# A change to a kernel

A Trainium2 kernel in raw Bass. Each change is traced through the code before it is run; then its result is given, and at the end why.

## The inputs

From the reference program:

~~~python
kernel_name = 'mk_xattn_seq_d2_seqx_r4_23e115'
~~~

The reference program's inputs, by name, type and shape:

~~~text
x: float32 [4, 512, 512]
ctx_1024: float32 [4, 1024, 256]
pos_1xS: int32 [1, 512]
mask_BxS_ik0: int32 [4, 512]
L0_xattn_W_mem: float32 [512, 256]
L0_xattn_W_gate: float32 [512, 1024]
L0_xattn_b_gate: float32 [512]
L0_xattn_norm_w: float32 [512]
L1_xattn_ln_in_w: float32 [512]
L1_xattn_ln_post_attn_w: float32 [512]
L1_xattn_ln_post_cross_w: float32 [512]
L1_xattn_v_qkv: float32 [512, 1536]
L1_xattn_l_qkv: float32 [512, 1536]
L1_xattn_v_dense: float32 [512, 512]
L1_xattn_l_dense: float32 [512, 512]
L1_xattn_cq_w: float32 [512, 256]
L1_xattn_ckv_w: float32 [256, 512]
L1_xattn_cdense_w: float32 [256, 512]
L1_xattn_v_gate: float32 [512, 1376]
L1_xattn_v_up: float32 [512, 1376]
L1_xattn_v_down: float32 [1376, 512]
L1_xattn_l_gate: float32 [512, 1376]
L1_xattn_l_up: float32 [512, 1376]
L1_xattn_l_down: float32 [1376, 512]
~~~

## The kernel

This version passes the check below. Parts that the changes do not touch are left out, as marked.

~~~python
from contextlib import ExitStack
import concourse.bass as bass
from concourse import mybir
F32 = mybir.dt.float32
F32R = mybir.dt.float32r
BF16 = mybir.dt.bfloat16
I32 = mybir.dt.int32
ALU = mybir.AluOpType
ACT = mybir.ActivationFunctionType
AX = mybir.AxisListType
P = 128
BANK = 512
EPS = 1e-6
class Lane:
    def __init__(self, engine, sem):
        self.engine, self.sem, self.count, self.passed = engine, sem, 0, {}
    def wait(self, *after):
        for sem, value in marks(after):
# ... lines 19 to 21 left out
    def do(self, emit, *after):
        self.wait(*after)
        self.count += 1
        emit(self.engine).then_inc(self.sem, 1)
        return (self.sem, self.count)
    def dma(self, port, out, in_, *after):
        self.wait(*after)
        port.count += 16
        self.engine.dma_start(out, in_).then_inc(port.sem, 16)
        return (port.sem, port.count)
# ... lines 32 to 42 left out
class Slot:
    def __init__(self, view, port=None):
        self.view, self.port, self.freed = view, port, []
class Ring:
    def __init__(self, slots):
        self.slots, self.next = slots, 0
    def take(self):
        slot = self.slots[self.next % len(self.slots)]
        self.next += 1
        return slot
    def skip_to_multiple(self, n):
        self.next = -(-self.next // n) * n
def f32(ap):
    return ap.bitcast(F32)
# ... lines 57 to 61 left out
def gemm(out, passes):
    def emit(e):
        for i, (lhsT, rhs) in enumerate(passes):
            last = e.matmul(out, lhsT, rhs, start=(i == 0), stop=(i == len(passes) - 1))
        return last
    return emit
def xattn_block(nc, dims, ins, const, out):
    B, T, D, E, M, NH, I = (dims[k] for k in ("B", "T", "D", "E", "M", "NH", "I"))
    HD, CC = D // NH, E
    CHD = CC // NH
    DT, TT, ET, MT = D // P, T // P, E // P, M // P
    assert T == BANK and D == BANK and M == 2 * BANK and HD == 32 and CHD == 16
    GH = P // HD
    L0_SCALE, SELF_SCALE, CROSS_SCALE = D ** -0.5, HD ** -0.5, CHD ** -0.5
    top = ExitStack()
    def sem(name):
        return top.enter_context(nc.semaphore(name))
# ... lines 79 to 82 left out
    sp = Lane(nc.sync, sem("sp_done"))
    all_ports = []
    def on_pool(emit, *after):
        return pool.do(emit, *after, (pool.sem, pool.count) if pool.count else None)
    def port(name):
        all_ports.append(Port(sem(name)))
        return all_ports[-1]
    def alloc(ctx, name, shape, dt=F32):
        return ctx.enter_context(nc.sbuf_tensor(name, shape, dt))
    def ring(ctx, name, n, shape, dt=F32, dma=False):
        return Ring([Slot(alloc(ctx, f"{name}{i}", shape, dt), port(f"{name}{i}_dma") if dma else None)
                     for i in range(n)])
    def pair(ctx, name, shape):
        return alloc(ctx, name + "_hi", shape, F32R), alloc(ctx, name + "_lo", shape, F32R)
# ... lines 97 to 104 left out
    def split(src, hi, lo, *after, copier=None):
        if copier is None:
            m_hi = act.do(lambda e: e.activation(hi, src, ACT.Copy), *after)
        else:
            m_hi = copier(hi, src, *after)
        m_lo = dve.do(lambda e: e.tensor_tensor(lo, src, f32(hi), ALU.subtract), *after, m_hi)
        return [m_hi, m_lo]
    hT = alloc(top, "hT", [P, B, DT, T])
# ... lines 113 to 121 left out
    VEXP, LEXP = 0, 1
    c_port = port("const_dma")
    for dst, src in ((ident[:, :], const["ident"]), (mean_w[:, :], const["mean_w"]),
# ... lines 125 to 129 left out
        consts = sp.dma(c_port, dst, src)
    eps_set = dve.do(lambda e: e.memset(eps_col[:, :], EPS))
    self_qk = nc.dram_tensor("self_qk", [B, 2, DT, 2, P, T], F32, kind="Internal").ap()
    self_v = nc.dram_tensor("self_v", [B, TT, P, D], F32, kind="Internal").ap()
    cross_k = nc.dram_tensor("cross_k", [B, ET, 2, P, M], F32, kind="Internal").ap()
    cross_v = nc.dram_tensor("cross_v", [B, MT, P, CC], F32, kind="Internal").ap()
    cross_q = nc.dram_tensor("cross_q", [B, ET, 2, P, T], F32, kind="Internal").ap()
    def norm_buffers(ctx, name, n=1, squares=2):
        return {"sq": ring(ctx, name + "_sq", squares, [P, T]), "rstd": ring(ctx, name + "_rstd", n, [P, T])}
    def square_sum(src, buf, *after):
        total = buf["rstd"].take()
        for t in range(DT):
            dst = buf["sq"].take() if t else total
            m = act.do(lambda e: e.activation(dst.view[:, :], src[:, t, :], ACT.Square), *after, dst.freed)
            if t == 0:
                added = m
            else:
                added = dve.do(lambda e: e.tensor_tensor(total.view[:, :], total.view[:, :], dst.view[:, :],
                                                         ALU.add), m, added)
                dst.freed = [added]
        return total, added
    def norm_rstd(total, ready, banks):
        bank = banks.take()
        m = pe.do(gemm(bank.view, [(mean_w[:, :], total.view[:, :])]), ready, bank.freed, consts)
        m = act.do(lambda e: e.activation(total.view[:, :], bank.view, ACT.Sqrt, bias=eps_col[:, 0:1]), m, eps_set)
        bank.freed = [m]
        return total, dve.do(lambda e: e.reciprocal(total.view[:, :], total.view[:, :]), m)
    def scaled(dst, src, norm, t, r, *after):
# ... lines 158 to 163 stand in the diff
            s = staging.take()
            rows, src = source(i)
            m = sp.dma(s.port, s.view[0:rows, 0:width], src, s.freed)
            raw = s.view[0:rows, 0:width]
            ms = split(raw, w[0][0:rows, i, 0:width], w[1][0:rows, i, 0:width], m)
            s.freed = ms
            out.append(ms)
        return out
    def pick(dst, mask, kl, ml, kv, mv, *after):
        m = act.do(lambda e: e.activation(dst, kl.view, ACT.Copy), ml, *after)
        kl.freed = [m]
        m = dve.do(lambda e: e.copy_predicated(dst, mask.bitcast(mybir.dt.uint16), kv.view), m, mv)
        kv.freed = [m]
        return m
    def bank_ring(first, n, width=1):
        return Ring([Slot(psum[:, first + i * width:first + (i + 1) * width, :] if width > 1 else psum[:, first + i, :])
# ... lines 180 to 182 left out
    every = slice(None)
    until_b = top.enter_context(ExitStack())
    cos = alloc(until_b, "cos", [P, T])
    sin = alloc(until_b, "sin", [P, T])
    turn_r = alloc(until_b, "turn_r", [P, P], F32R)
    is_v_row = alloc(until_b, "is_v_row", [P, B * TT, 1], BF16)
    with ExitStack() as ph:
        wm = pair(ph, "wm", [P, DT, E])
        wmT = pair(ph, "wmT", [P, ET, D])
        wgT = pair(ph, "wgT", [P, DT, D])
        wc = pair(ph, "wc", [P, ET, D])
        ckv = pair(ph, "ckv", [P, ET, 2 * CC])
        banks = bank_ring(0, 8)
        def load_x(b):
            h_ready[b] = sp.dma(port(f"x{b}_dma"), hT[:, b, :, :], ins["xT"][b].rearrange("(t p) n -> p t n", p=P))
        load_x(0)
        with ExitStack() as setup:
# ... lines 200 to 225 left out
            m1 = dve.do(lambda e: e.memset(picked[:, VEXP, :, T - 1:T], 0.0))
            m2 = dve.do(lambda e: e.tensor_tensor(picked[:, VEXP, :, 0:T - 1], types_f[:, :, 0:T - 1],
# ... lines 228 to 233 left out
            cols = ins["mask_cols"].rearrange("p (b t) -> p b t", b=B)
# ... lines 235 to 238 left out
            m1 = dve.do(lambda e: e.tensor_scalar(f1[:, :, :], this[:, :, :], 1.0, None, ALU.is_equal), ma)
            m2 = dve.do(lambda e: e.tensor_scalar(f2[:, :, :], following[:, :, :], 1.0, None, ALU.is_equal), mb, mc)
# ... lines 241 to 272 left out
        probs = ring(ph, "probs", 1, [P, M])
# ... lines 274 to 280 left out
        ready = {}
# ... lines 282 to 284 left out
        def take_memT(b):
            ready["memT"] = []
            for f in range(ET):
                for half in range(2):
                    s = mem_in.take()
                    cols = slice(half * T, (half + 1) * T)
# ... lines 291 to 293 left out
        def take_mem(b):
            ready["mem"] = []
            for quarter in range(4):
                s = mem_in.take()
                tiles = slice(quarter * MT // 4, (quarter + 1) * MT // 4)
                src = ins["ctx"][b].rearrange("(t p) e -> p t e", p=P)[:, tiles, :]
# ... lines 300 to 310 left out
        def cross_keys(b, i, half):
            cols = slice(half * BANK, (half + 1) * BANK)
# ... lines 313 to 327 left out
        def scores(qt):
            banks.skip_to_multiple(2)
            at = banks.next % 8
# ... lines 331 to 336 left out
            st, p = stat.take(), probs.take()
# ... lines 338 to 348 left out
        def turn_probs(qt, p, ready_p):
            out = []
            for half in range(2):
                k = banks.take()
                def emit(e):
                    for j in range(4):
                        at = (4 * half + j) * P
                        last = e.transpose(k.view[:, j * P:(j + 1) * P], p.view[:, at:at + P], ident[:, :])
                    return last
                turned = pe.do(emit, ready_p, k.freed)
                dst = slice(4 * half, 4 * half + 4), slice(qt * P, (qt + 1) * P)
# ... lines 360 to 369 left out
        for b in range(B):
# ... lines 371 to 393 left out
            for i in range(ET):
                k = banks.take()
                m = pe.do(gemm(k.view, products([(T_(mem, every, t, slice(i * P, i * P + P)),
                                                  T_(probsT, every, t, every)) for t in range(MT)])),
                          ready["mem"], free["probsT_in"], k.freed)
                k.freed = split(k.view, qT[0][:, i, :], qT[1][:, i, :], m, scored)
                a_ready += [k.freed]
            free["probsT"] = free["mem"] = [m]
            for f in range(DT):
                fcols = slice(f * P, (f + 1) * P)
                kz, kc = banks.take(), banks.take()
# ... lines 405 to 409 left out
                m = dve.do(lambda e: e.tensor_tensor(g.view[:, :], kz.view, zx[:, f, :], ALU.add),
                           mz, ready["zx"], g.freed)
# ... lines 412 to 417 left out
                h_ready[b] = dve.do(lambda e: e.tensor_tensor(hT[:, b, f, :], hT[:, b, f, :], g.view[:, :],
                                                              ALU.add), m, h_ready[b])
                g.freed = [h_ready[b]]
            free["qT"] = [mc]
            def finish_norm(b, total, m):
                r, m = norm_rstd(total, m, banks)
                for f in range(DT):
                    h_ready[b] = scaled(hT[:, b, f, :], hT[:, b, f, :], 0, f, r, m)
                r.freed = [h_ready[b]]
            rms = (b, *square_sum(hT[:, b, :, :], nb, h_ready[b]))
        finish_norm(*rms)
        barrier()
    with ExitStack() as ph:
        W3 = 3 * D
        wv = pair(ph, "wv_qkv", [P, DT, W3])
        wl = pair(ph, "wl_qkv", [P, DT, W3])
# ... lines 434 to 440 stand in the diff
        prod = ring(ph, "prod", 1, [P, T])
        qk_out = Ring([Slot(pair(ph, f"qk{i}", [P, T]), port(f"qk{i}_dma")) for i in range(2)])
        v_out = ring(ph, "sv_out", 1, [P, D], dma=True)
        w_ready = {}
        def load_part(part):
            cols = slice(part * D, (part + 1) * D)
            for x, w, name in ((LEXP, wl, "l_qkv"), (VEXP, wv, "v_qkv")):
                w_ready[x, part] = []
                for t in range(DT):
                    s = staging.take()
                    m = sp.dma(s.port, s.view[:, :], ins[name][t * P:(t + 1) * P, cols], s.freed)
                    s.freed = split(s.view[:, :], w[0][:, t, cols], w[1][:, t, cols], m)
                    w_ready[x, part] += [s.freed]
# ... lines 454 to 466 stand in the diff
            for expert, w in ((LEXP, wl), (VEXP, wv)):
                k = banks.take()
                pairs = [(T_(w, every, t, wcols), T_(x.view, every, t, xcols)) for t in range(DT)]
                m = pe.do(gemm(k.view, products([(c, a) for a, c in pairs] if rows else pairs)),
                          x.ready, w_ready[expert, part], k.freed)
                out.append((k, m))
            return out
        def rotate(b, part, f, s, hl, ms):
            kr = banks.take()
            mr = pe.do(gemm(kr.view, [(turn_r[:, :], hl.view[1][:, :]), (turn_r[:, :], hl.view[0][:, :])]),
                       ms, kr.freed)
            hl.freed = [mr]
            p = prod.take()
            m1 = dve.do(lambda e: e.tensor_tensor(s.view[:, :], s.view[:, :], cos[:, :], ALU.mult), ms)
            m2 = dve.do(lambda e: e.tensor_tensor(p.view[:, :], kr.view, sin[:, :], ALU.mult), mr, p.freed)
            kr.freed = [m2]
            m = on_pool(lambda e: e.tensor_tensor(s.view[:, :], s.view[:, :], p.view[:, :], ALU.add), m1, m2)
            p.freed = [m]
            o = qk_out.take()
            s.freed = split(s.view[:, :], o.view[0][:, :], o.view[1][:, :], m, o.freed)
            sp.dma(o.port, self_qk[b, part, f, 0, :, :], f32(o.view[0][:, :]), s.freed)
            o.freed = [sp.dma(o.port, self_qk[b, part, f, 1, :, :], f32(o.view[1][:, :]))]
# ... lines 489 to 491 left out
        for b in range(B):
            for i in range(2 * DT):
                part, f = divmod(i, DT)
                (kl, ml), (kv, mv) = expert_banks(x, slice(part * D + f * P, part * D + (f + 1) * P), every, part,
# ... lines 496 to 498 left out
                s = raw.take()
                m = pick(s.view[:, :], picked[:, VEXP, b, :], kl, ml, kv, mv, s.freed)
                hl = raw_hl.take()
                turning = (b, part, f, s, hl, split(s.view[:, :], hl.view[0][:, :], hl.view[1][:, :], m, hl.freed))
                if b == 0 and i in (1, 4):
                    load_part(1 + i // 4)
                if b + 1 < B and i == 4:
                    following_x = normed(b + 1)
            for t in range(TT):
                (kl, ml), (kv, mv) = expert_banks(x, slice(2 * D, W3), slice(t * P, (t + 1) * P), 2, True)
                if t == 0:
                    rotate(*turning)
                    turning = None
                s = v_out.take()
                mask = is_v_row[:, b * TT + t, :].to_broadcast([P, D])
                m = pick(s.view[:, :], mask, kl, ml, kv, mv, s.freed)
                s.freed = [sp.dma(s.port, self_v[b, t, :, :], s.view[:, :], m)]
            x.freed = [mv]
            x = following_x
# ... lines 518 to 526 stand in the diff
            st = stage[g]
            h, c = divmod(unit, chunks)
            s = score_sets.take()
            m = pe.do(set_views["row"](s, st, h, row_blocks[c]), st["loaded"], s.freed)
            s.freed = [dve.do(lambda e: e.tensor_reduce(
                st["max"].view[:, h * TT + col:h * TT + col + 1], view, AX.X, ALU.max), m, st["max"].freed)
                for col, view in set_views["maxima"](s, row_blocks[c])]
            st["maxed"] += s.freed
        def maxima_to_rows(g):
            st = stage[g]
            k = misc.take()
            n = G * TT
            m = pe.do(lambda e: e.transpose(k.view[0:n, 0:P], st["max"].view[:, 0:n], ident[:, :]),
                      st["maxed"], k.freed)
            st["max"].freed = [m]
            neg = bufs["neg"].take()
            m1 = dve.do(lambda e: e.tensor_scalar(neg.view[0][0:n, :], k.view[0:n, 0:P], -1.0, None, ALU.mult),
                        m, neg.freed)
            m2 = dve.do(lambda e: e.scalar_tensor_tensor(out=neg.view[1][0:n, :], in0=k.view[0:n, 0:P], scalar=-1.0,
                                                         in1=f32(neg.view[0][0:n, :]), op0=ALU.mult,
                                                         op1=ALU.subtract), m1)
            k.freed = [m1, m2]
            for part in range(2):
                row = f32(st["q"].view[neg_rows + part:neg_rows + part + 1, :, :]).rearrange(
                    "o h (t n) -> o (h t) n", n=P)
                st["neg_in"] = sp.dma(neg.port, row, f32(neg.view[part][0:n, :]), m1, m2)
            neg.freed = [st["neg_in"]]
        def exps(g, unit):
            st = stage[g]
            h, c = divmod(unit, chunks)
# ... lines 557 to 567 stand in the diff
            first = h % heads_per_out == 0 and c == 0
            last = h % heads_per_out == heads_per_out - 1 and c == chunks - 1
            if first:
                st["acc"] = accs.take()
# ... lines 572 to 597 stand in the diff
                yield
            m = dve.do(lambda e: e.tensor_tensor(ctx.view[:, :], ctx.view[:, :], sums.view[:, :], ALU.mult), ms)
            sums.freed = [m]
            yield from finish(n, ctx, m)
        def start(g):
# ... lines 603 to 610 stand in the diff
            turning, due = due, []
            while rows_done < min(groups * units, rows_by(n)):
                rows_of(*divmod(rows_done, units))
                rows_done += 1
                if rows_done % units == 0:
                    (due if rows_done > n + units else turning).append(rows_done // units - 1)
# ... lines 617 to 622 stand in the diff
                done, at, *operands = waiting.pop(0)
                m = values(done, at, *operands)
                if at == units - 1:
                    stage[done]["v_done"](m)
                for tasks in (side, closing):
                    for task in tasks[:1]:
                        if next(task, "over") == "over":
                            tasks.remove(task)
        drain(closing)
        drain(side)
    def drain(tasks):
        while tasks:
            for _ in tasks.pop(0):
                pass
    def stack(ctx, name, width, n_rows):
        return alloc(ctx, name, [n_rows, 4, width], F32R)
    with ExitStack() as ph:
        NEG = 3 * HD
        wdv, wdl = pair(ph, "wdv", [P, DT, D]), pair(ph, "wdl", [P, DT, D])
        q_ring = Ring([Slot(stack(ph, f"sq{i}", T, P)) for i in range(3)])
        k_ring = Ring([Slot(stack(ph, f"sk{i}", T, P)) for i in range(3)])
        for r_, n_ in ((q_ring, "sq"), (k_ring, "sk")):
            for i, s in enumerate(r_.slots):
                s.ports = [port(f"{n_}{i}_{j}_dma") for j in range(3)]
        VW = 2 * HD
        VEND = TT * NH * VW
        v_ring = ring(ph, "sv", 2, [P, VEND + VW])
        v_rows = ring(ph, "sv_rows", 1, [P, D], dma=True)
        bufs = {"max": ring(ph, "smax", 3, [P, 4 * TT]),
                "neg": Ring([Slot(pair(ph, f"sneg{i}", [4 * TT, P]), port(f"sneg{i}_dma")) for i in range(2)]),
                "probs": ring(ph, "sprobs", 3, [P, 1280]),
                "sums": ring(ph, "ssums", 2, [P, T]), "ctx": ring(ph, "sctx", 2, [P, T])}
        xs = pair(ph, "cx", [P, DT, T])
        xe = ring(ph, "cxe", 2, [P, T], dma=True)
        for s in k_ring.slots:
# ... lines 658 to 660 left out
        for vs in v_ring.slots:
# ... lines 662 to 667 left out
        state = {}
        def load_group(g):
            b, f = divmod(g, DT)
            q, k = q_ring.take(), k_ring.take()
            ms = []
            for s, part, order in ((q, 0, (0, 1, 0)), (k, 1, (0, 0, 1))):
                for j, hl in enumerate(order):
                    src = self_qk[b, part, f, hl, :, :].rearrange("(h r) t -> r h t", h=GH)
                    ms.append(sp.dma(s.ports[j], f32(s.view[j * HD:(j + 1) * HD, :, :]), src, s.freed))
            def v_lhs(h, t):
                head = f * GH + h
                at = (t * NH + head) * VW
                return vs.view[:, at:at + P]
            def v_done(m):
                if f == DT - 1:
                    vs.freed = [m]
            vs, v_ready = values_of(b, f)
            return {"q": q, "k": k, "loaded": ms, "v_lhs": v_lhs, "v_ready": v_ready, "v_done": v_done}
        def values_of(b, f):
            if f == 0:
                vs = v_ring.take()
                vms = []
                for t in range(TT):
                    r_ = v_rows.take()
                    m = sp.dma(r_.port, r_.view[:, :], self_v[b, t, :, :], r_.freed)
                    dst = vs.view[:, t * NH * VW:(t + 1) * NH * VW].rearrange("p (h w) -> p h w", w=VW)[:, :, 0:HD]
                    src = r_.view[:, :].rearrange("p (h w) -> p h w", w=HD)
                    vms.append(on_pool(lambda e, dst=dst, src=src: e.tensor_copy(dst, src), m, vs.freed))
                    r_.freed = vms[-1:]
                state["v"] = vs, vms
            return state["v"]
        def flat(s):
            return s.view.rearrange("p a n -> p (a n)")
        def row_scores(s, st, h, blocks):
            def emit(e):
                for i in blocks:
                    n = P * (i + 1)
                    at = at_of[n]
# ... lines 706 to 708 left out
                    last = e.matmul(o[:, at + n - P:at + n], ident16[:, :], causal[:, 0, :], start=False, stop=True,
                                    skip_group_check=True)
                return last
            return emit
        def col_scores(s, st, h, blocks):
            def emit(e):
                for j in blocks:
                    n = T - P * j
                    at = at_of[n]
# ... lines 718 to 720 left out
                    last = e.matmul(o[:, at:at + P], ident16[:, :], causal[:, 1, :], start=False, stop=True,
                                    skip_group_check=True)
# ... lines 723 to 728 left out
        def pv_blocks(blocks):
            return [(j, slice(j * P, T), slice(at_of[T - j * P], at_of[T - j * P] + T - j * P)) for j in blocks]
        xs_free, xs_ready, side = [], {}, []
        def finish(n, ctx, m):
            b, f = divmod(n, DT)
            yield
            if f == 0:
                drain(side)
            ctx.freed = split(ctx.view[:, :], xs[0][:, f, :], xs[1][:, f, :], m, xs_free)
            xs_ready.setdefault(b, []).append(ctx.freed)
            if f == DT - 1:
                side.append(dense(b))
        def dense(b):
            for f in range(DT):
                yield
                both = []
                for w, w_ready in ((wdl, wdl_ready), (wdv, wdv_ready)):
                    k = outs.take()
                    pairs = [(T_(w, every, t, slice(f * P, (f + 1) * P)), T_(xs, every, t, every)) for t in range(DT)]
                    both.append((k, pe.do(gemm(k.view, products(pairs)), xs_ready[b], w_ready, k.freed)))
# ... lines 749 to 751 left out
                h_ready[b] = dve.do(lambda e: e.tensor_tensor(hT[:, b, f, :], hT[:, b, f, :], s.view[:, :], ALU.add),
                                    m, h_ready[b])
                s.freed = [h_ready[b]]
            xs_free[:] = [mv]
        attention(B * DT, GH, sets, outs, outs, bufs, load_group, [range(TT)], [range(TT)],
                  SELF_SCALE, views, NEG, pv_blocks, 1, finish, side, lag=2, group_slots=3,
                  rows_by=lambda n: n + GH + 3)
        barrier()
    with ExitStack() as ph:
        wcq = pair(ph, "wcq", [P, DT, CC])
        staging = ring(ph, "cq_stage", 4, [P, CC], dma=True)
        nb = norm_buffers(ph, "n2", n=B)
        tmp = ring(ph, "cn_tmp", 2, [P, T])
        cns = Ring([Slot(pair(ph, f"cn{i}", [P, DT, T])) for i in range(2)])
        q_out = Ring([Slot(pair(ph, f"cq{i}", [P, T]), port(f"cq{i}_dma")) for i in range(2)])
# ... lines 767 to 781 stand in the diff
                                                  T_(cn.view, every, t, every)) for t in range(DT)])),
                          ms, wcq_ready, k.freed)
                s = q_out.take()
                k.freed = split(k.view, s.view[0][:, :], s.view[1][:, :], m, s.freed)
                sp.dma(s.port, cross_q[b, i, 0, :, :], f32(s.view[0][:, :]), k.freed)
                s.freed = [sp.dma(s.port, cross_q[b, i, 1, :, :], f32(s.view[1][:, :]))]
            cn.freed = [m]
        barrier()
    with ExitStack() as ph:
        NEG = 4 * CHD + 32
        wcd = pair(ph, "wcd", [P, ET, D])
        q_ring = Ring([Slot(stack(ph, f"xq{i}", T, P)) for i in range(2)])
        k_ring = Ring([Slot(stack(ph, f"xk{i}", M, P)) for i in range(2)])
# ... lines 795 to 820 stand in the diff
        GPT = P // (4 * CHD)
        state = {}
        def load_group(g):
            b, i = divmod(g, NH // 4)
            f, part0 = i // GPT, (i % GPT) * 4 * CHD
            q, k = q_ring.take(), k_ring.take()
            ms = []
            for s, dram, order in ((q, cross_q, (0, 1, 0, 1)), (k, cross_k, (0, 0, 1, 1))):
# ... lines 829 to 857 stand in the diff
                for half in range(2):
                    last = e.matmul(s.view[:, half, :], st["q"].view[0:NEG, h, i * P:(i + 1) * P],
                                    st["k"].view[0:NEG, h, half * BANK:(half + 1) * BANK], start=True, stop=True)
                return last
            return emit
        def col_scores(s, st, h, blocks):
            def emit(e):
                for n, j in enumerate(blocks):
                    last = e.matmul(s.view[:, n, :], st["k"].view[0:NEG + 2, h, j * P:(j + 1) * P],
                                    st["q"].view[0:NEG + 2, h, :], start=True, stop=True)
                return last
            return emit
        views = {"row": row_scores, "col": col_scores,
                 "maxima": lambda s, blocks: [(blocks[0], s.view.rearrange("p a n -> p (a n)"))],
                 "used": lambda s: s.view.rearrange("p a n -> p (a n)")}
        def pv_blocks(blocks):
            return [(j, slice(0, T), slice(n * BANK, (n + 1) * BANK)) for n, j in enumerate(blocks)]
        side, cs_free, cs_ready = [], [], {}
        def finish(n, ctx, m):
            b, f = divmod(n, ET)
            yield
            if f == 0:
                drain(side)
            ctx.freed = split(ctx.view[:, :], cs[0][:, f, :], cs[1][:, f, :], m, cs_free)
            cs_ready.setdefault(b, []).append(ctx.freed)
            if f == ET - 1:
                side.append(dense(b))
        def dense(b):
            for f in range(DT):
                yield
                k = outs.take()
                m = pe.do(gemm(k.view, products([(T_(wcd, every, t, slice(f * P, f * P + P)), T_(cs, every, t, every))
                                                 for t in range(ET)])), cs_ready[b], wcd_ready, k.freed)
                h_ready[b] = dve.do(lambda e: e.tensor_tensor(hT[:, b, f, :], hT[:, b, f, :], k.view, ALU.add),
                                    m, h_ready[b])
                k.freed = [h_ready[b]]
            cs_free[:] = [m]
        def rows_by(n):
            g, unit = divmod(n, 4 * TT)
# ... lines 897 to 903 stand in the diff
        xn = pair(ph, "mn", [P, B * DT, T])
        tmp = ring(ph, "mtmp", 2, [P, T])
        nb = norm_buffers(ph, "n3", 1)
        up_w = Ring([Slot(pair(ph, f"up_w{i}", [P, 4 * DT, P])) for i in range(2)])
        down_w = Ring([Slot(pair(ph, f"down_w{i}", [P, 2, D])) for i in range(2)])
        up_stage = ring(ph, "up_stage", 2, [P, DT, P], dma=True)
        down_stage = ring(ph, "down_stage", 1, [P, D], dma=True)
        act_buf = ring(ph, "silu", 2, [P, T])
        hid = Ring([Slot([pair(ph, f"hid{i}_{x}", [P, T]) for x in "vl"]) for i in range(2)])
# ... lines 913 to 928 stand in the diff
            ums, dms = [], []
            for j, name in enumerate(("v_gate", "v_up", "l_gate", "l_up")):
                s = up_stage.take()
                m = sp.dma(s.port, s.view[:, :, 0:n],
                           ins[name].rearrange("(t p) i -> p t i", p=P)[:, :, i * P:i * P + n], s.freed)
                s.freed = split(s.view[:, :, 0:n], u.view[0][:, j * DT:(j + 1) * DT, 0:n],
                                u.view[1][:, j * DT:(j + 1) * DT, 0:n], m, u.freed)
                ums += [s.freed]
            for x, name in enumerate(("v_down", "l_down")):
                s = down_stage.take()
                m = sp.dma(s.port, s.view[0:n, :], ins[name][i * P:i * P + n, :], s.freed)
                s.freed = split(s.view[0:n, :], d.view[0][0:n, x, :], d.view[1][0:n, x, :], m, d.freed)
                dms += [s.freed]
            return n, u, d, ums, dms
        def hidden(b, tile):
            n, u, d, ums, dms = tile
            hd = hid.take()
            ready = []
            for x in (VEXP, LEXP):
                kg, ku = gu_banks.take(), gu_banks.take()
                done = []
                for j, k in ((2 * x, kg), (2 * x + 1, ku)):
                    done.append(pe.do(gemm(k.view[0:n, :], products(
                        [(T_(u.view, every, j * DT + t, slice(0, n)), T_(xn, every, b * DT + t, every))
                         for t in range(DT)])), xn_ready[b], ums, k.freed))
# ... lines 954 to 962 left out
                a.freed = split(a.view[0:n, :], hd.view[x][0][0:n, :], hd.view[x][1][0:n, :], m, hd.freed)
                ready += [a.freed]
            u.freed = done
            return hd, ready
        def down(b, tile, hd, ready):
            n, u, d, ums, dms = tile
            for f in range(DT):
                k = o_banks.take()
                m = pe.do(gemm(k.view, products(
                    [((d.view[0][0:n, x, f * P:(f + 1) * P], d.view[1][0:n, x, f * P:(f + 1) * P]),
                      (hd.view[x][0][0:n, :], hd.view[x][1][0:n, :])) for x in (VEXP, LEXP)])),
                    ready, dms, k.freed)
                h_ready[b] = dve.do(lambda e, f=f, k=k, b=b: e.tensor_tensor(hT[:, b, f, :], hT[:, b, f, :], k.view,
                                                                             ALU.add), m, h_ready[b])
                k.freed = [h_ready[b]]
            hd.freed = [m]
            d.freed = [m]
        def write_out(b):
# ... lines 981 to 990 stand in the diff
                        write_out(pend[0])
                pend = now
                if b == 1 and i + 1 < IT:
                    following = load_tile(i + 1)
            tile = following
        down(*pend)
        write_out(B - 1)
        sp.wait(stores)
    top.close()
_NAMES = {"ctx": "ctx_1024", "pos": "pos_1xS", "mask": "mask_BxS_ik0"}
_NAMES.update({n: "L0_xattn_" + n for n in ("W_mem", "W_gate", "b_gate", "norm_w")})
# ... lines 1002 to 1005 left out
def constants(T, D, NH):
    import numpy as np
    HD = D // NH
# ... lines 1009 to 1016 left out
    at = np.arange(P)
    low = np.where(at[None, :] > at[:, None], -1e38, 0.0)
    return {
        "ident": np.eye(P, dtype=np.float32), "mean_w": np.full((P, P), 1.0 / D, np.float32),
        "causal": np.stack([low, low.T], axis=1).astype(np.float32),
        "rope": rope, "turn": turn,
        "row_no": (np.arange(T // P)[None, :] * P + at[:, None]).astype(np.float32),
    }
def kernel(**inputs):
# ... lines 1026 to 1038 left out
    B, D, T = arrays["xT"].shape
    M, E = arrays["ctx"].shape[1:]
    dims = dict(B=B, T=T, D=D, E=E, M=M, NH=16, I=arrays["v_gate"].shape[1])
    for views, of, suffix in ((ins, dict(arrays), "_dram"), (const, constants(T, D, dims["NH"]), "_const")):
        for name, a in of.items():
            arrays.pop(name, None)
            arrays[name + suffix] = a
            views[name] = nc.dram_tensor(name + suffix, a.shape, mybir.dt.from_np(a.dtype),
# ... lines 1047 to 1051 left out
~~~

## The check

Each version is built for the chip and then run in the instruction-level simulator with its race detector on. The run must end, and the outputs must be finite and agree with the reference within bounds. A version can fail by a data race, a semaphore race, a deadlock, NaN or inf, wrong values, a read of memory that it has not written, or a refusal by the build. The simulator fills memory that was never written with NaN and refuses most reads of bytes that still belong to an earlier tile.

## Change 1, to the kernel above

~~~diff
--- before.py
+++ after.py
@@ -158,6 +158,21 @@
         return dve.do(lambda e: e.scalar_tensor_tensor(out=dst, in0=src, scalar=norm_ws[:, norm, t:t + 1],
                                                        in1=r.view[:, :], op0=ALU.mult, op1=ALU.mult),
                       *after, consts)
+    def normalised(jobs, tmp, r, rm):
+        out, pending = [], []
+        def low(s, lo, hi, m, m_hi):
+            s.freed = [dve.do(lambda e: e.tensor_tensor(lo, s.view[:, :], f32(hi), ALU.subtract), m, m_hi)]
+            out.append([m_hi, s.freed])
+        for src, norm, t, hi, lo, after in jobs:
+            s = tmp.take()
+            m = scaled(s.view[:, :], src, norm, t, r, rm, s.freed)
+            m_hi = act.do(lambda e: e.activation(hi, s.view[:, :], ACT.Copy), m, after)
+            pending.append((s, lo, hi, [m, after], m_hi))
+            r.freed = [m]
+            if len(pending) > 1:
+                low(*pending.pop(0))
+        low(*pending.pop(0))
+        return out
     def load_split(w, n, source, staging, width):
         out = []
         for i in range(n):
@@ -434,7 +449,7 @@
         staging = ring(ph, "qkv_stage", 2, [P, D], dma=True)
         banks = bank_ring(0, 8)
         xs = Ring([Slot(pair(ph, f"xn{i}", [P, DT, T])) for i in range(2)])
-        tmp = ring(ph, "xn_tmp", 1, [P, T])
+        tmp = ring(ph, "xn_tmp", 2, [P, T])
         nb = norm_buffers(ph, "n1", squares=1)
         raw = ring(ph, "raw", 2, [P, T])
         raw_hl = Ring([Slot(pair(ph, "raw_hl", [P, T]))])
@@ -454,13 +469,8 @@
         def normed(b):
             r, rm = norm_rstd(*square_sum(hT[:, b, :, :], nb, h_ready[b]), banks)
             x = xs.take()
-            x.ready = []
-            for t in range(DT):
-                s = tmp.take()
-                m = scaled(s.view[:, :], hT[:, b, t, :], 1, t, r, rm, s.freed)
-                s.freed = split(s.view[:, :], x.view[0][:, t, :], x.view[1][:, t, :], m, x.freed)
-                x.ready += [s.freed]
-            r.freed = [m]
+            x.ready = normalised([(hT[:, b, t, :], 1, t, x.view[0][:, t, :], x.view[1][:, t, :], x.freed)
+                                  for t in range(DT)], tmp, r, rm)
             return x
         def expert_banks(x, wcols, xcols, part, rows):
             out = []
@@ -518,9 +528,11 @@
         barrier()
     until_b.close()
     def attention(groups, G, score_sets, accs, misc, bufs, load_group, row_blocks, col_blocks, scale,
-                  set_views, neg_rows, pv_blocks, heads_per_out, finish, side, lag, group_slots, rows_by):
+                  set_views, neg_rows, pv_blocks, heads_per_out, finish, side, lag, group_slots, rows_by,
+                  split_probs=None):
         stage = {}
         closing = []
+        unsplit = []
         chunks = len(col_blocks)
         units = G * chunks
         def rows_of(g, unit):
@@ -557,11 +569,26 @@
             s = score_sets.take()
             m = pe.do(set_views["col"](s, st, h, col_blocks[c]), st["neg_in"], s.freed)
             p = bufs["probs"].take()
+            ready = []
+            if split_probs:
+                hl = bufs["probs_hl"].take()
+                ready = [act.do(lambda e: e.activation(hl.view[0][:, :], set_views["used"](s), ACT.Exp, scale=scale),
+                                m, hl.freed)]
             s.freed = [act.do(lambda e: e.activation(p.view[:, :], set_views["used"](s), ACT.Exp, scale=scale),
                               m, p.freed)]
             if unit == units - 1:
                 st["q"].freed = st["k"].freed = [m]
+            if split_probs:
+                unsplit.append((p, hl, ready, s.freed))
+                return hl, ready
             return p, s.freed
+        def low_probs(p, hl, ready, exped):
+            parts = []
+            for cols, put in ((slice(0, split_probs), dve.do), (slice(split_probs, None), on_pool)):
+                parts.append(put(lambda e: e.tensor_tensor(hl.view[1][:, cols], p.view[:, cols],
+                                                           f32(hl.view[0][:, cols]), ALU.subtract), ready, exped))
+            p.freed = parts
+            ready.extend(parts)
         def values(g, unit, p, ready):
             st = stage[g]
             h, c = divmod(unit, chunks)
@@ -572,26 +599,39 @@
             acc = st["acc"]
             parts = list(pv_blocks(col_blocks[c]))
             def emit(e):
+                whole = p.view[::-1] if split_probs else [p.view]
                 for n, (block, cols, pcols) in enumerate(parts):
-                    x = e.matmul(acc.view[:, cols], st["v_lhs"](h, block), p.view[:, pcols],
-                                 start=first and n == 0, stop=last and n == len(parts) - 1, skip_group_check=True)
+                    for part, probs in enumerate(whole):
+                        x = e.matmul(acc.view[:, cols], st["v_lhs"](h, block), probs[:, pcols],
+                                     start=first and n == part == 0,
+                                     stop=last and n == len(parts) - 1 and part == len(whole) - 1,
+                                     skip_group_check=True)
                 return x
             m = pe.do(emit, ready, st["v_ready"], acc.freed if first else None)
             p.freed = [m]
             if last:
+                at = 64 if split_probs else 32
                 n = (g * G + h) // heads_per_out
                 rows = slice(32 * (n % 4), 32 * (n % 4) + 32)
                 if n % 4 == 0:
-                    stage["o"] = bufs["ctx"].take(), bufs["sums"].take(), []
-                ctx, sums, ms = stage["o"]
+                    low = bufs["low"].take() if split_probs else None
+                    stage["o"] = bufs["ctx"].take(), bufs["sums"].take(), low, []
+                ctx, sums, low, ms = stage["o"]
                 m1 = act.do(lambda e: e.activation(ctx.view[rows, :], acc.view[0:32, :], ACT.Copy), m, ctx.freed)
-                m2 = dve.do(lambda e: e.tensor_copy(sums.view[rows, :], acc.view[32:64, :]), m, sums.freed)
+                m2 = dve.do(lambda e: e.tensor_copy(sums.view[rows, :], acc.view[at:at + 32, :]), m, sums.freed)
                 acc.freed = [m1, m2]
-                ms += [m1, m2]
+                if low:
+                    acc.freed += [act.do(lambda e: e.activation(low.view[rows, :], acc.view[32:64, :], ACT.Copy),
+                                         m, low.freed)]
+                ms += acc.freed
                 if n % 4 == 3:
-                    closing.append(close(n // 4, ctx, sums, ms))
+                    closing.append(close(n // 4, ctx, sums, low, ms))
             return m
-        def close(n, ctx, sums, ms):
+        def close(n, ctx, sums, low, ms):
+            if low:
+                yield
+                ms = [dve.do(lambda e: e.tensor_tensor(ctx.view[:, :], ctx.view[:, :], low.view[:, :], ALU.add), ms)]
+                low.freed = ms
             for half in range(2):
                 cols = slice(half * T // 2, (half + 1) * T // 2)
                 ms = [dve.do(lambda e: e.reciprocal(sums.view[:, cols], sums.view[:, cols]), ms)]
@@ -603,8 +643,11 @@
             stage[g] = load_group(g)
             stage[g]["max"] = bufs["max"].take()
             stage[g]["maxed"] = []
+            if "spread" in stage[g]:
+                closing.append(stage[g]["spread"])
         for g in range(min(groups, group_slots)):
             start(g)
+        drain(closing)
         rows_done, due, waiting = 0, [], []
         for n in range(groups * units):
             g, unit = divmod(n, units)
@@ -617,6 +660,8 @@
             for ready_group in turning:
                 maxima_to_rows(ready_group)
             waiting.append((g, unit, *exps(g, unit)))
+            while len(unsplit) > (n < groups * units - 1):
+                low_probs(*unsplit.pop(0))
             if unit == units - 1 and g + group_slots < groups:
                 start(g + group_slots)
             while len(waiting) > lag or (waiting and n == groups * units - 1):
@@ -767,15 +812,11 @@
         banks = bank_ring(0, 8)
         wcq_ready = load_split(wcq, DT, lambda i: (P, ins["cq_w"][i * P:(i + 1) * P, :]), staging, CC)
         sums = [square_sum(hT[:, b, :, :], nb, h_ready[b]) for b in range(B)]
+        rstds = [norm_rstd(*sums[b], banks) for b in range(B)]
         for b in range(B):
-            r, rm = norm_rstd(*sums[b], banks)
             cn = cns.take()
-            ms = []
-            for t in range(DT):
-                s = tmp.take()
-                m = scaled(s.view[:, :], hT[:, b, t, :], 2, t, r, rm, s.freed)
-                s.freed = split(s.view[:, :], cn.view[0][:, t, :], cn.view[1][:, t, :], m, cn.freed)
-                ms += [s.freed]
+            ms = normalised([(hT[:, b, t, :], 2, t, cn.view[0][:, t, :], cn.view[1][:, t, :], cn.freed)
+                             for t in range(DT)], tmp, *rstds[b])
             for i in range(ET):
                 k = banks.take()
                 m = pe.do(gemm(k.view, products([(T_(wcq, every, t, slice(i * P, i * P + P)),
@@ -795,26 +836,28 @@
         for r_, n_ in ((q_ring, "xq"), (k_ring, "xk")):
             for i, s in enumerate(r_.slots):
                 s.ports = [port(f"{n_}{i}_{j}_dma") for j in range(4)]
-        VW = 4 * CHD
-        VEND = MT * NH * VW
-        v_ring = ring(ph, "xv", 2, [P, VEND + VW])
-        v_rows = ring(ph, "xv_rows", 2, [P, CC], dma=True)
+        VW = 6 * CHD
+        VEND = MT * 4 * VW
+        v_ring = Ring([Slot(alloc(ph, f"xv{i}", [P, VEND + 2 * CHD], F32R)) for i in range(3)])
+        v_rows = ring(ph, "xv_rows", 1, [P, MT, 4 * CHD], dma=True)
         bufs = {"max": ring(ph, "xmax", 2, [P, 4 * TT]),
                 "neg": Ring([Slot(pair(ph, f"xneg{i}", [4 * TT, P]), port(f"xneg{i}_dma")) for i in range(2)]),
-                "probs": ring(ph, "xprobs", 5, [P, 1024]),
-                "sums": ring(ph, "xsums", 1, [P, T]), "ctx": ring(ph, "xctx", 2, [P, T])}
+                "probs": ring(ph, "xprobs", 2, [P, 1024]),
+                "probs_hl": Ring([Slot(pair(ph, f"xprobs_hl{i}", [P, 1024])) for i in range(3)]),
+                "sums": ring(ph, "xsums", 1, [P, T]), "low": ring(ph, "xlow", 1, [P, T]),
+                "ctx": ring(ph, "xctx", 2, [P, T])}
         cs = pair(ph, "cctx", [P, ET, T])
         staging = ring(ph, "cd_stage", 2, [P, D], dma=True)
-        for s in k_ring.slots:
-            z = on_pool(lambda e, s=s: e.memset(f32(s.view[64:96, :, :]), 0.0))
-            s.freed = [z, on_pool(lambda e, s=s: e.memset(f32(s.view[96:P, :, :]), 1.0))]
-        for s in q_ring.slots:
-            s.freed = [on_pool(lambda e, s=s: e.memset(f32(s.view[64:P, :, :]), 0.0))]
-        for vs in v_ring.slots:
-            z = on_pool(lambda e: e.memset(vs.view[:, :], 0.0))
-            pairs = vs.view[:, 0:VEND].rearrange("p (h o w) -> p h o w", o=2, w=VW)
-            vs.freed = [on_pool(lambda e: e.memset(pairs[:, :, o, (2 + o) * CHD:(3 + o) * CHD], 1.0), z)
-                        for o in range(2)]
+        for k, q, put in ((k_ring.slots[0], q_ring.slots[0], dve.do), (k_ring.slots[1], q_ring.slots[1], on_pool)):
+            k.pads = [put(lambda e: e.memset(f32(k.view[64:96, :, :]), 0.0)),
+                      put(lambda e: e.memset(f32(k.view[96:P, :, :]), 1.0))]
+            q.pads = [put(lambda e: e.memset(f32(q.view[64:P, :, :]), 0.0))]
+        for n, vs in enumerate(v_ring.slots):
+            put = on_pool if n else dve.do
+            z = put(lambda e: e.memset(f32(vs.view[:, :]), 0.0))
+            vs.freed = [put(lambda e: e.memset(f32(vs.view[:, 0:VEND]).rearrange(
+                "p (n w) -> p n w", w=2 * VW)[:, :, o * VW + (4 + o) * CHD:o * VW + (5 + o) * CHD], 1.0), z)
+                for o in range(2)]
         wcd_ready = load_split(wcd, ET, lambda i: (P, ins["cdense_w"][i * P:(i + 1) * P, :]), staging, D)
         sets = bank_ring(0, 3, 2)
         accs, outs = bank_ring(6, 1), bank_ring(7, 1)
@@ -829,29 +872,28 @@
                 for j, hl in enumerate(order):
                     src = dram[b, f, hl, part0:part0 + 4 * CHD, :].rearrange("(h r) t -> r h t", h=4)
                     ms.append(sp.dma(s.ports[j], f32(s.view[j * CHD:(j + 1) * CHD, :, :]), src, s.freed))
+            vs, v_ready = v_ring.take(), []
+            r_ = v_rows.take()
+            m_in = sp.dma(r_.port, r_.view[:, :, :], cross_v[b, :, :, i * 4 * CHD:(i + 1) * 4 * CHD].rearrange(
+                "t p w -> p t w"), r_.freed)
+            def spread():
+                yield
+                yield
+                for a in range(4):
+                    at = a * VW + a % 2 * CHD
+                    hi, lo = (vs.view[:, 0:VEND].rearrange("p (t n) -> p t n", t=MT)[
+                        :, :, at + k * 2 * CHD:at + k * 2 * CHD + CHD] for k in range(2))
+                    raw = r_.view[:, :, a * CHD:(a + 1) * CHD]
+                    m = on_pool(lambda e: e.tensor_copy(hi, raw), m_in, vs.freed)
+                    v_ready.append(on_pool(lambda e: e.tensor_tensor(lo, raw, f32(hi), ALU.subtract), m))
+                r_.freed = v_ready[-1:]
             def v_lhs(h, t):
-                at = (t * NH + i * 4 + h) * VW
+                at = (t * 4 + h) * VW
                 return vs.view[:, at:at + P]
             def v_done(m):
-                if i == NH // 4 - 1:
-                    vs.freed = [m]
-            vs, v_ready = values_of(b, i)
-            return {"q": q, "k": k, "loaded": ms, "v_lhs": v_lhs, "v_ready": v_ready, "v_done": v_done}
-        def values_of(b, i):
-            if i == 0:
-                vs = v_ring.take()
-                vms = []
-                for t in range(MT):
-                    r_ = v_rows.take()
-                    m = sp.dma(r_.port, r_.view[:, :], cross_v[b, t, :, :], r_.freed)
-                    for o in range(2):
-                        dst = vs.view[:, t * NH * VW:(t + 1) * NH * VW].rearrange("p (h o w) -> p h o w", o=2, w=VW)[
-                            :, :, o, o * CHD:(o + 1) * CHD]
-                        src = r_.view[:, :].rearrange("p (h o w) -> p h o w", o=2, w=CHD)[:, :, o, :]
-                        vms.append(on_pool(lambda e, dst=dst, src=src: e.tensor_copy(dst, src), m, vs.freed))
-                    r_.freed = vms[-2:]
-                state["v"] = vs, vms
-            return state["v"]
+                vs.freed = [m]
+            return {"q": q, "k": k, "loaded": ms + q.pads + k.pads, "v_lhs": v_lhs, "v_ready": v_ready,
+                    "v_done": v_done, "spread": spread()}
         def row_scores(s, st, h, blocks):
             (i,) = blocks
             def emit(e):
@@ -897,7 +939,8 @@
             return 4 * TT * (g + 1) + min(4 * TT, -(-(unit + 1) * 4 * TT // (4 * TT - 2)))
         attention(B * NH // 4, 4, sets, accs, outs, bufs, load_group, [(i,) for i in range(TT)],
                   [(2 * j, 2 * j + 1) for j in range(MT // 2)], CROSS_SCALE, views,
-                  NEG, pv_blocks, 2, finish, side, lag=3, group_slots=2, rows_by=rows_by)
+                  NEG, pv_blocks, 2, finish, side, lag=3, group_slots=2, rows_by=rows_by,
+                  split_probs=384)
         barrier()
     with ExitStack() as ph:
         IT = -(-I // P)
@@ -913,16 +956,10 @@
         gu_banks = bank_ring(0, 4)
         o_banks = bank_ring(4, 4)
         xn_ready = []
-        for b in range(B):
+        def take_norm(b):
             r, rm = norm_rstd(*square_sum(hT[:, b, :, :], nb, h_ready[b]), gu_banks)
-            ms = []
-            for t in range(DT):
-                s = tmp.take()
-                m = scaled(s.view[:, :], hT[:, b, t, :], 3, t, r, rm, s.freed)
-                s.freed = split(s.view[:, :], xn[0][:, b * DT + t, :], xn[1][:, b * DT + t, :], m)
-                ms += [m, s.freed]
-            r.freed = [m]
-            xn_ready.append(ms)
+            xn_ready.append(normalised([(hT[:, b, t, :], 3, t, xn[0][:, b * DT + t, :], xn[1][:, b * DT + t, :], None)
+                                        for t in range(DT)], tmp, r, rm))
         def load_tile(i):
             n = min(P, I - i * P)
             u, d = up_w.take(), down_w.take()
@@ -981,10 +1018,14 @@
             stores.append(sp.dma(port(f"out{b}_dma"), out[b].rearrange("(t p) n -> p t n", p=P), hT[:, b, :, :],
                                  h_ready[b]))
         pend = None
+        take_norm(0)
         tile = load_tile(0)
+        take_norm(1)
         for i in range(IT):
             for b in range(B):
                 now = (b, tile, *hidden(b, tile))
+                if i == 0 and b + 2 < B:
+                    take_norm(b + 2)
                 if pend:
                     down(*pend)
                     if i == IT - 1 and b > 0:
~~~

### Trace

1. The hunks in order.
   - `normalised` is new: `tmp` slots, rstd slot `r`, DVE and ACT.
   - qkv `xn_tmp` goes from 1 to 2 slots, and `normed` calls `normalised`.
   - `attention` gains `split_probs` and `unsplit`. `exps` writes `probs_hl`, `low_probs` subtracts on DVE and Pool, and `values` multiplies both parts. `close` adds `low`.
   - `start` queues `spread`, with `drain(closing)` after the start loop and the `unsplit` loop after `exps`.
   - The cross-query norm computes all rstds first.
   - Cross phase: `VW` 96, three `xv` slots in F32R, `xv_rows` one slot, `xprobs` 2, `xprobs_hl` 3, new `xlow`. Pads move to `k.pads` and `q.pads`. V loads per group with a deferred `spread`, and `split_probs=384`.
   - MLP: `take_norm` is interleaved with the tiles.

2. `normalised`, by hand with 4 jobs and 2 slots. Job 0 takes slot 0. Job 1 takes slot 1 and `low(0)` sets slot 0's `freed`. Job 2 takes slot 0 with that mark, and `low(1)` then frees slot 1. Job 3 takes slot 1, and the final `low` handles job 3. Does the slot mark cover the ACT read? `low` waits `m_hi`, so its mark follows that read. `x.freed` guards hi through `after` and lo through `[m, after]`. `r.freed` is the last `scaled`, the last reader of r. Closed. With `after` None, the flattening in `marks` is left out of the text.

3. Cross-query norm and MLP norm. The `n2` rstd ring has B slots, so computing all rstds first reuses none. In the MLP, `take_norm(0)` and `take_norm(1)` come before `hidden(0)`, and `take_norm(b + 2)` at i = 0 precedes `hidden(b + 2)` and any `down` on that b. The single rstd slot is guarded by `r.freed`. Closed.

4. Pads. Loads write partitions 0 to 63, pads write 64 to 127, so the bytes are disjoint. Could the `neg` row DMA at partition 96 meet the q memset? That DMA waits m1 and m2, which derive from row scores, which wait `st["loaded"]`, and that now includes `q.pads + k.pads`. Ordered.

5. V layout. CHD = 16, E = 256, MT = 8. `VEND` = 8·4·96 = 3072, and the slot is 3104 wide. The last `v_lhs` starts at 31·96 = 2976 and ends at 3104, which fits. Hi sits in columns 0 to 31, lo in 32 to 63 and ones in 64 to 95, matching the reads of `acc.view[0:32]`, `[32:64]` and `[at:at + 32]` with at = 64. Gaps are zeroed by the memset. The indices agree.

6. Space. The old `xv` took about 66 KB and the new one 3·12416 = 37 KB. Probs go from 20 KB to 8 + 24 KB, and `xlow` adds 2 KB. The phase shrinks, so no space problem appears.

7. `v_rows`. It has one slot and one port. `load_group` does `r_ = v_rows.take()` and then `m_in = sp.dma(r_.port, ..., r_.freed)`. The only assignment to `r_.freed` is at the end of `spread`, after two bare yields. Does that run between the first two loads? The code is `for g in range(min(groups, group_slots)): start(g)` with `drain(closing)` after the loop, and `group_slots=2`. So:
   - start(0): DMA into `xv_rows0`, port mark 16, `freed` = [].
   - start(1): same slot, `freed` still [], DMA into the same bytes, port mark 32, no wait on anything that reads or finishes the first.
   - drain: `spread` for group 0 waits for 16 and copies from `xv_rows0`; group 1's then waits for 32.
   
   Both DMAs are issued by SP. The Trainium skill's DMA page says two DMAs through the same engine are not ordered; only a wait on the completion semaphore orders them. No SP wait on the first V DMA stands between them: the q and k loads of group 1 go to other slots with empty `freed`. Two unordered writes therefore meet on one buffer, and group 0's Pool reads are unordered with the second write. The wait for 16 can also be filled by a mix of both DMAs' increments, which the same page warns about. Group 0 can thus get group 1's rows.

8. Later loads of `v_rows`. Start(2) follows unit 3 of group 0, after the initial drain set `r_.freed`, so that load waits. The fault of step 7 belongs to the opening of the phase.

9. `probs`, 2 slots. Unit n is split at iteration n + 1, so exps(2) sees `p.freed` from low_probs(0), issued at iteration 1. Closed. The condition `len(unsplit) > (n < groups * units - 1)` empties the list on the last trip, and `ready` is the same list object that `values` uses later. Closed.

10. `probs_hl`, 3 slots, lag 3. `hl.freed` is set only in `values`, as `p.freed = [m]`. After iterations 0, 1 and 2, `waiting` holds 3 entries, which is not `> lag`. At iteration 3 `exps` runs first and takes slot 3 % 3 = 0 with `freed` = []. Only afterwards does `values` pop unit 0. Does anything else order them? On PE the column scores of unit 3 come before values(0), and the ACT write into hl slot 0 waits only for those scores. values(0) waits for unit 0's marks, already met. PE reads hl slot 0 while ACT overwrites it, with no wait either way. A middle trip, n = 7: slot 1 carries the mark of values(1), while values(4) is issued after exps(7). The same gap recurs on every trip from 3 on. The self call has 3 slots and lag 2, so unit n − 3 is already popped there. The old cross call had 5 slots for lag 3.

11. PSUM of the cross phase. `acc.freed` gathers m1, m2 and the `low` copy, all waited on by the next first matmul. Within one accumulator only the first matmul carries `start`, since `first and n == part == 0` requires both to be 0. Closed.

12. Weighing. Two unordered overlaps are certain from the printed waits: the double DMA into `xv_rows0` at the start of cross attention, and ACT against PE on `xprobs_hl` from unit 3. The first comes earlier and has a semaphore side as well, but the overlapping writes themselves have no ordering. The forecast is a data race, with a semaphore race on the `xv_rows0` port as the nearest alternative and wrong values behind both.

Verdict before the run: it fails with a data race (chance of passing: 3 in 100).

### Result

The version failed with a data race.

~~~text
RaceCondition: Single-core race (core 0)
WRITE(xv_rows0) without proper synchronization with prior op WRITE(xv_rows0) that updates xv_rows0_dma to 16, but this WRITE only waited on xv_rows0_dma >= 0. Both are SDMA packets (numbered per (queue, engine) ring, over the whole run, in the order their producers registered them): prior is packets on HWDGE queue of SP (qSPDynamicHW) engines 0,1,2,3,4,5,6,7,8,9,10,11,12,13,14,15 (#418 on engine 0); current is packets on HWDGE queue of SP (qSPDynamicHW) engines 0,1,2,3,4,5,6,7,8,9,10,11,12,13,14,15 (#427 on engine 0): same ring (engine 0), but no packet from #418 up to (not including) #427 car [cut]
Prior Instruction I-10265 :  SP DMACopy out=[dt.float32@xv_rows0_set:[[512, 128], [64, 8], [1, 64]]] in=[dt.float32@cross_v_set:[[256, 128], [32768, 8], [1, 64]]] queue=qSPDynamicHW mode=Copy oob_is_err=True cce_op=AluOpType.bypass single_packet=False ant_dge_precooked=True  update:S[xv_rows0_dma]+=16
Current Instruction I-10274 :  SP DMACopy out=[dt.float32@xv_rows0_set:[[512, 128], [64, 8], [1, 64]]] in=[dt.float32@cross_v_set+64:[[256, 128], [32768, 8], [1, 64]]] queue=qSPDynamicHW mode=Copy oob_is_err=True cce_op=AluOpType.bypass single_packet=False ant_dge_precooked=True  update:S[xv_rows0_dma]+=16
~~~

## Trying a fix

Step 7: I-10265 and I-10274 are the V loads of groups 0 and 1; the second awaited `xv_rows0_dma` >= 0, not 16. Two slots match `group_slots=2`. Step 10's same slip, three `probs_hl` slots under `lag=3`, needs a fourth.

~~~diff
--- before.py
+++ after.py
@@ -840,9 +840,9 @@
         VEND = MT * 4 * VW
         v_ring = Ring([Slot(alloc(ph, f"xv{i}", [P, VEND + 2 * CHD], F32R)) for i in range(3)])
-        v_rows = ring(ph, "xv_rows", 1, [P, MT, 4 * CHD], dma=True)
+        v_rows = ring(ph, "xv_rows", 2, [P, MT, 4 * CHD], dma=True)
         bufs = {"max": ring(ph, "xmax", 2, [P, 4 * TT]),
                 "neg": Ring([Slot(pair(ph, f"xneg{i}", [4 * TT, P]), port(f"xneg{i}_dma")) for i in range(2)]),
                 "probs": ring(ph, "xprobs", 2, [P, 1024]),
-                "probs_hl": Ring([Slot(pair(ph, f"xprobs_hl{i}", [P, 1024])) for i in range(3)]),
+                "probs_hl": Ring([Slot(pair(ph, f"xprobs_hl{i}", [P, 1024])) for i in range(4)]),
                 "sums": ring(ph, "xsums", 1, [P, T]), "low": ring(ph, "xlow", 1, [P, T]),
                 "ctx": ring(ph, "xctx", 2, [P, T])}
~~~

Groups 0 and 1 load separate slots and ports; group 2 finds the mark of group 0's `spread`. `exps(n)` reuses the slot of unit n - 4, whose `values` ran in the trip before. The additions are 2048 and 8192 bytes per partition; V, row, probability and `xlow` buffers total 84352, against 88576 in the passing version. One more port uses one more semaphore. The remaining risk is a fault in the cross or MLP phase that this race hid. Chance of passing: 86 in 100.

The patched version passed the check.

The pass confirms that the two added slots together remove the reported race and let the whole check finish; the patched version was not run on a chip. The `probs_hl` hunk was not run alone, so its need rests on the code. The patch cures the fault and keeps the change whole, giving up SBUF space and one semaphore. By the code, calling `drain(closing)` after each opening `start(g)` would also mend the row buffer, since the second load would then wait for group 0's copies; this was not run.

## Why change 1 failed

The deciding rule comes from the Trainium skill's DMA page: without a completion wait, the writes of a later DMA are not ordered after the writes of an earlier one, even on the same queue. Before the change, `values_of` set `r_.freed = vms[-2:]` in the same loop trip as the load, so the next load of a slot always found its mark. A chip would be harmed as well, because group 0's copies may read group 1's rows.

The trace in hindsight. Step 7 decided it, with the right slot, marks and missing wait. Step 8 is false in "Start(2) follows unit 3 of group 0": `units = G * chunks` is 4·4 = 16, so it follows unit 15. Its conclusion about the initial drain stands.

Step 10's second fault holds in the code. The patched version lacks it, since with four slots `exps(n)` reuses the slot of unit n − 4, already released one trip before. No message names this pair, and that fault alone was not run. Step 2 left the handling of None to left-out lines; the patched version's pass settles that it builds and runs.

To carry over. When a ring slot's release is moved into a deferred generator, count how many times the slot is taken before that generator first runs to its end. When a ring is released by a lagged consumer that runs after the next take, check that it has more slots than the lag, or that another wait orders the reuse.
